# A change to a kernel

A Trainium2 kernel in Tile for eight cores. Each change is traced through the code before it is run; then its result is given, and at the end why.

## The inputs

From the reference program:

~~~python
kernel_name = 'mk_conv_preact_d1_conv_nchw128_fff1d3'
_drawn_inputs = setup_float32
def setup_float32(seed: int = 0):
    np.random.seed(seed)
    _w = jnp.asarray
    def _rec_inputs():
        import jax
        import jax.numpy as jnp
        _gk = jax.random.key(0)
        x = -0.0003972 + 0.9999 * jax.random.normal(jax.random.fold_in(_gk, 1), (64, 128, 64, 25), jnp.float32)
        return x
    x = _rec_inputs()
    def _L0_conv_setup():
        import jax, jax.numpy as jnp
        import numpy as np
        N_HEAD = 8
        key = jax.random.key(0)
        ks = jax.random.split(key, 5)
        N, C, T, V = (64, 128, 64, 25)
        x = jax.random.normal(ks[0], (N, C, T, V), dtype=jnp.float32)
        Wa = jax.random.normal(ks[1], (C, C), dtype=jnp.float32) * (1.0 / np.sqrt(C))
        ba = jax.random.normal(ks[2], (C,), dtype=jnp.float32) * 0.01
        Wp = jax.random.normal(ks[3], (C, C), dtype=jnp.float32) * (1.0 / np.sqrt(C))
        bp = jax.random.normal(ks[4], (C,), dtype=jnp.float32) * 0.01
        temp = jnp.ones((N_HEAD, 1), dtype=jnp.float32)
        denom_bias = jnp.zeros((N_HEAD, 1, 1), dtype=jnp.float32)
        return {'x': x, 'Wa': Wa, 'ba': ba, 'Wp': Wp, 'bp': bp, 'temp': temp, 'denom_bias': denom_bias}
    _L0_conv_all = _L0_conv_setup()
    _L0_conv_in = {k: v for k, v in _L0_conv_all.items() if k in ('Wa', 'ba', 'Wp', 'bp', 'temp', 'denom_bias', )}
    del _L0_conv_all
    return {
        "x": x,
        "L0_conv_Wa": _L0_conv_in["Wa"],
        "L0_conv_ba": _L0_conv_in["ba"],
        "L0_conv_Wp": _L0_conv_in["Wp"],
        "L0_conv_bp": _L0_conv_in["bp"],
        "L0_conv_temp": _L0_conv_in["temp"],
        "L0_conv_denom_bias": _L0_conv_in["denom_bias"],
    }
def setup_float32(seed=0):
    import zlib
    import numpy as np
    out = dict(_drawn_inputs(seed))
    spreads = {'L0_conv_temp': (1.0, 0.6), 'L0_conv_denom_bias': (0.0, 2.0)}
    factors = {'L0_conv_Wa': 25.622, 'L0_conv_ba': 200.0, 'L0_conv_Wp': 25.876, 'L0_conv_bp': 8.0}
    for name, (base, spread) in spreads.items():
        noise = np.random.default_rng([zlib.crc32(name.encode()), seed]).standard_normal(out[name].shape)
        drawn = base * np.exp(spread * noise) if base else spread * noise
        out[name] = jnp.asarray(drawn.astype(out[name].dtype))
    for name, factor in factors.items():
        out[name] = (out[name] * factor).astype(out[name].dtype)
    return out
def setup_inputs():
    return {k: jnp.asarray(v).astype(jnp.bfloat16) for k, v in setup_float32(0).items()}
~~~

## The kernel

This version passes the check below.

~~~python
import numpy as np
import ml_dtypes
from concourse import mybir, bass
from concourse.libnrt import PhysicalAddress, get_dma_mask_from_physical, logical_to_physical_core_id
BF = mybir.dt.bfloat16
F32 = mybir.dt.float32
F16 = mybir.dt.float16
A = mybir.AluOpType
AF = mybir.ActivationFunctionType
AX = mybir.AxisListType.X
EPS_DEN = 1e-8
NB = 13
T = 1600
HALF = [(0, 6), (6, 13)]
LO = [0, 768]
LEN = [768, 832]
RING = 4
P = 9.5
XN, W0, W1, T0, TOT1, C1, SM0, SM1, SM2, PR, TOT2, D1, Y0, O0, X0 = (
    1, 4, 1.5, 6, 9.5, 11, 14, 17, 20, 18, 21.5, 23, 25, 26, 30)
def input_shard_spec():
    return {"x": (("core_a", "core_b", "hbm"), None, None, None)}
def blk_tokens(b):
    return (1472, 1600) if b == 12 else (128 * b, 128 * b + 128)
def const_bf16():
    i = np.arange(128)
    eye = np.eye(128)
    tri = (i[:, None] <= i[None, :]).astype(np.float32)
    late = (i[:, None] >= 64).astype(np.float32)
    head = (i[:, None] // 16 == np.arange(8)[None, :]).astype(np.float32)
    cols = [eye, tri, tri * late, np.ones((128, 128)), np.ones((128, 128)) * late, head]
    return np.concatenate(cols, axis=1).astype(ml_dtypes.bfloat16)
def const_carry():
    cm = np.zeros((44, T), np.float32)
    t = np.arange(T)
    for k in range(12):
        cm[k] = cm[32 + k] = t >= 128 * (k + 1)
    return cm.astype(ml_dtypes.bfloat16)
def const_select():
    m = np.zeros((NB + 1, 8, NB, 8, 16), np.float32)
    for b in range(NB):
        for h in range(8):
            m[b, h, b, h] = -1.0
            m[NB, h, b, h] = 1.0
    return m.reshape(112, NB * 128).astype(np.float16)
def const_f32():
    i = np.arange(128)
    eye = np.eye(128)
    avg = (i[:, None] // 4 == i[None, :] // 4) * 0.25
    return np.concatenate([eye, avg, np.ones((128, 128))], axis=1).astype(np.float32)
def kernel(tc, ins, outs):
    nc = tc.nc
    ctx = nc.allow_low_precision(reason="bf16 operands of fp32 accumulations")
    with ctx:
        _kernel(tc, nc, ins, outs)
def _kernel(tc, nc, ins, outs):
    V, S, G, PE = nc.vector, nc.scalar, nc.gpsimd, nc.tensor
    xv = ins["x"].rearrange("n c t v -> n c (t v)")
    ov = outs[0].rearrange("n c t v -> n c (t v)")
    cb_d = nc.inline_tensor(const_bf16(), name="cb_d")
    sel_d = nc.inline_tensor(const_select(), name="sel_d")
    cc_d = nc.inline_tensor(const_carry(), name="cc_d")
    cf_d = nc.inline_tensor(const_f32(), name="cf_d")
    with tc.sbuf_pool(name="const", bufs=1) as cp, \
            tc.sbuf_pool(name="land", bufs=1) as lp, \
            tc.sbuf_pool(name="work", bufs=2) as wp, \
            tc.psum_pool(name="big", bufs=3) as bigp, \
            tc.psum_pool(name="sm", bufs=2) as smp:
        S.preload_act_table_set("natural_log_exp_and_others")
        xs = [cp.tile([128, T], BF, name=f"x{s}") for s in range(8)]
        land = [lp.tile([128, 7, T], BF, name=f"land{k}") for k in range(RING)]
        cb = cp.tile([128, 5 * 128 + 8], BF, name="cb")
        cf = cp.tile([128, 384], F32, name="cf")
        cm = cp.tile([44, T], BF, name="cm")
        sel = cp.tile([112, NB, 128], F16, name="sel")
        wa_n = cp.tile([128, 128], BF, name="wa_n")
        wp_n = cp.tile([128, 128], BF, name="wp_n")
        vec = cp.tile([128, 2], BF, name="vec")
        tmpb = cp.tile([128, 8], BF, name="tmpb")
        nc.sync.dma_start(out=xs[0][:], in_=xv[0])
        nc.scalar.dma_start(out=cf[:], in_=cf_d[:])
        nc.scalar.dma_start(out=cb[:], in_=cb_d[:])
        nc.sync.dma_start(out=wa_n[:], in_=ins["L0_conv_Wa"][:, :])
        nc.sync.dma_start(out=wp_n[:], in_=ins["L0_conv_Wp"][:, :])
        nc.sync.dma_start(out=vec[:, 0:1], in_=ins["L0_conv_ba"][:].unsqueeze(1))
        nc.sync.dma_start(out=vec[:, 1:2], in_=ins["L0_conv_bp"][:].unsqueeze(1))
        nc.sync.dma_start(out=tmpb[:], in_=ins["L0_conv_temp"][:, :].rearrange("h o -> o h").to_broadcast([128, 8]))
        nc.scalar.dma_start(out=cm[:], in_=cc_d[:])
        nc.scalar.dma_start(out=sel[:], in_=sel_d[:].rearrange("k (b c) -> k b c", c=128))
        for s in range(1, 8):
            nc.sync.dma_start(out=xs[s][:], in_=xv[s])
        eye, tri, tri12, ones, ones64 = (cb[:, 128 * k:128 * k + 128] for k in range(5))
        eyef, avgf, onesf = (cf[:, 128 * k:128 * k + 128] for k in range(3))
        waT = cp.tile([128, 128], BF, name="waT")
        wpT = cp.tile([128, 128], BF, name="wpT")
        tb = cp.tile([128, 8], BF, name="tb")
        bias = cp.tile([128, 2], F32, name="bias")
        t0 = smp.tile([128, 1024], BF, name="T", tag="s")
        PE.transpose(t0[:, 0:128], wa_n[:], eye)
        PE.transpose(t0[:, 128:256], wp_n[:], eye)
        V.tensor_copy(out=waT[:], in_=t0[:, 0:128])
        V.tensor_scalar(out=wpT[:], in0=t0[:, 128:256], scalar1=-1.0, scalar2=None, op0=A.mult)
        V.tensor_tensor(out=tb[:], in0=tmpb[:], in1=cb[:, 640:648], op=A.mult)
        V.tensor_copy(out=bias[:, 1:2], in_=vec[:, 1:2])
        s0 = smp.tile([128, 512], F32, name="sm", tag="s")
        PE.matmul(s0[:, 0:1], lhsT=waT[:], rhs=vec[:, 1:2], start=True, stop=True)
        V.tensor_tensor(out=bias[:, 0:1], in0=vec[:, 0:1], in1=s0[:, 0:1], op=A.subtract)
        crs = [cp.tile([44, 128], BF, name=f"cr{k}") for k in range(4)]
        for c in crs:
            V.memset(c[:], 0.0)
        epsb = cp.tile([128, 1], F32, name="epsb")
        V.memset(epsb[:], 1e-5)
        tinyb = cp.tile([128, 1], F32, name="tinyb")
        V.memset(tinyb[:], 1e-18)
        mvs = cp.tile([128, 8, 2], F32, name="mvs")
        rs = cp.tile([128, 2, 8], F32, name="rs")
        qs = [cp.tile([128, NB + 1, 8], F32, name=f"q{k}") for k in range(3)]
        for q in qs:
            V.memset(q[:, NB], 0.0)
        def stats(s):
            st = wp.tile([128, 4, 6], F32, name="st")
            for k in range(4):
                V.bn_stats(out=st[:, k], in_=xs[s][:, 400 * k:400 * k + 400])
            V.bn_aggr(out=mvs[:, s], in_=st[:])
        def finish_stats(a, z):
            n = z - a
            mean, var = mvs[:, a:z, 0], mvs[:, a:z, 1]
            m2 = wp.tile([128, 6], F32, name="m2")
            V.tensor_tensor(out=m2[:, 0:n], in0=mean, in1=mean, op=A.mult)
            V.tensor_tensor(out=var, in0=var, in1=m2[:, 0:n], op=A.add)
            p = smp.tile([128, 512], F32, name="avg", tag="s")
            PE.matmul(p[:, 0:2 * n], lhsT=avgf, rhs=mvs[:, a:z].rearrange("p s k -> p (s k)"), start=True, stop=True)
            g = wp.tile([128, 6, 2], F32, name="g")
            V.tensor_copy(out=g[:, 0:n].rearrange("p s k -> p (s k)"), in_=p[:, 0:2 * n])
            V.tensor_tensor(out=m2[:, 0:n], in0=g[:, 0:n, 0], in1=g[:, 0:n, 0], op=A.mult)
            V.tensor_tensor(out=m2[:, 0:n], in0=g[:, 0:n, 1], in1=m2[:, 0:n], op=A.subtract)
            S.activation(out=m2[:, 0:n], in_=m2[:, 0:n], func=AF.Ln, bias=epsb[:])
            S.activation(out=rs[:, 0, a:z], in_=m2[:, 0:n], func=AF.Exp, scale=-0.5)
            V.tensor_tensor(out=m2[:, 0:n], in0=g[:, 0:n, 0], in1=rs[:, 0, a:z], op=A.mult)
            V.tensor_scalar(out=rs[:, 1, a:z], in0=m2[:, 0:n], scalar1=-1.0, scalar2=bias[:, 1:2],
                            op0=A.mult, op1=A.add)
        def block_sums(stat, cr, p):
            for b in range(12):
                if b < 6:
                    PE.matmul(p[:, 128 * b:128 * b + 128], lhsT=stat[:, b], rhs=tri, start=b % 4 == 0, stop=False,
                              skip_group_check=True)
            for b in range(12):
                PE.matmul(p[:, 1008 + b:1009 + b], lhsT=stat[:, b], rhs=ones[:, 0:1], start=False, stop=False,
                          skip_group_check=True)
            tot = wp.tile([128, 12], F32, name="tot")
            V.tensor_copy(out=tot[:], in_=p[:, 1008:1020])
            sp = p[0:12, 768:896]
            PE.matmul(sp, lhsT=tot[:], rhs=eyef, start=False, stop=False, is_transpose=True, skip_group_check=True)
            V.tensor_copy(out=cr[0:12, :], in_=sp)
            V.tensor_tensor(out=cr[32:44, :], in0=sp, in1=cr[0:12, :], op=A.subtract)
        def second_half(stat):
            p = bigp.tile([128, 1024], F32, name="big")
            for b in range(6, NB):
                c0 = 128 * (b - 6)
                w = 64 if b == 12 else 128
                m = tri12[:, 64:128] if b == 12 else tri
                PE.matmul(p[:, c0:c0 + w], lhsT=stat[:, b], rhs=m, start=c0 % 512 == 0, stop=False,
                          skip_group_check=True)
            return p
        def carry(p, cr, h):
            for c0 in range(0, LEN[h], 512):
                w = min(512, LEN[h] - c0)
                PE.matmul(p[:, c0:c0 + w], lhsT=cr[:], rhs=cm[:, LO[h] + c0:LO[h] + c0 + w],
                          start=False, stop=True, skip_group_check=True)
        SL = [slice(LO[h], LO[h] + LEN[h]) for h in range(2)]
        def all_stats():
            for s in range(8):
                stats(s)
                if s < 2:
                    finish_stats(s, s + 1)
                yield 2.5 * (s + 1)
            finish_stats(2, 8)
        def sample(s):
            xn = wp.tile([128, T], BF, name="xn", bufs=4)
            eng = V if s == 0 else G
            eng.tensor_scalar(out=xn[:], in0=xs[s][:], scalar1=rs[:, 0, s:s + 1], scalar2=rs[:, 1, s:s + 1],
                              op0=A.mult, op1=A.add)
            w = wp.tile([128, T], BF, name="w", bufs=4)
            sq = wp.tile([128, T], BF, name="sq", bufs=3)
            sqT = wp.tile([128, NB, 128], BF, name="sqT")
            for h in range(2):
                yield W0 + h * W1
                p = bigp.tile([128, 1024], F32, name="big")
                for c0 in range(0, LEN[h], 512):
                    n = min(512, LEN[h] - c0)
                    PE.matmul(p[:, c0:c0 + n], lhsT=waT[:], rhs=xn[:, LO[h] + c0:LO[h] + c0 + n], start=True, stop=True)
                S.activation(out=w[:, SL[h]], in_=p[:, 0:LEN[h]], func=AF.Identity, bias=bias[:, 0:1])
                eng = V if s == 0 else G
                eng.tensor_tensor(out=sq[:, SL[h]], in0=w[:, SL[h]], in1=w[:, SL[h]], op=A.mult)
                yield T0 + h * W1
                tp = smp.tile([128, 1024], BF, name="T", tag="s")
                b0, b1 = HALF[h]
                for b in range(b0, b1):
                    a, z = blk_tokens(b)
                    PE.transpose(tp[:, 128 * (b - b0):128 * (b - b0) + 128], sq[:, a:z], eye)
                V.tensor_copy(out=sqT[:, b0:b1], in_=tp[:, 0:128 * (b1 - b0)].rearrange("p (b c) -> p b c", c=128))
            yield TOT1
            cr = crs[2 * (s % 2)]
            p = bigp.tile([128, 1024], F32, name="big")
            block_sums(sqT, cr, p)
            ratio = wp.tile([128, T], BF, name="ratio")
            for h in range(2):
                if h == 1:
                    yield C1
                    p = second_half(sqT)
                carry(p, cr, h)
                l = wp.tile([128, 832], F32, name="l")
                S.activation(out=l[:, 0:LEN[h]], in_=p[:, 0:LEN[h]], func=AF.Ln, bias=tinyb[:])
                S.activation(out=ratio[:, SL[h]], in_=l[:, 0:LEN[h]], func=AF.Exp, scale=-1.0)
                V.tensor_scalar(out=ratio[:, SL[h]], in0=ratio[:, SL[h]], scalar1=1e12, scalar2=None, op0=A.min)
                V.tensor_tensor(out=ratio[:, SL[h]], in0=ratio[:, SL[h]], in1=sq[:, SL[h]], op=A.mult)
            sq1 = wp.tile([128, NB, 128], BF, name="sq1", bufs=3)
            V.tensor_scalar(out=sq1[:], in0=sqT[:], scalar1=1.0, scalar2=None, op0=A.add)
            yield SM0
            p = smp.tile([128, 512], F32, name="sm", tag="s")
            for b in range(NB):
                a, z = blk_tokens(b)
                PE.matmul(p[:, 8 * b:8 * b + 8], lhsT=ratio[:, a:z], rhs=tb[:], start=b == 0, stop=False,
                          skip_group_check=True)
            mx = wp.tile([128, 8], F32, name="mx")
            V.tensor_reduce(out=mx[:], in_=p[:, 0:104].rearrange("p (b h) -> p h b", h=8), axis=AX, op=A.max)
            PE.matmul(p[0:8, 256:384], lhsT=mx[:], rhs=eyef, start=False, stop=False, is_transpose=True,
                      skip_group_check=True)
            m8 = wp.tile([8, 1], F32, name="m8")
            V.tensor_reduce(out=m8[:], in_=p[0:8, 256:384], axis=AX, op=A.max)
            dg = wp.tile([8, 8], F32, name="dg")
            V.tensor_scalar(out=dg[:], in0=eyef[0:8, 0:8], scalar1=m8[:], scalar2=-1.0, op0=A.mult, op1=A.mult)
            PE.matmul(p[:, 0:104].rearrange("p (b h) -> p b h", h=8), lhsT=onesf[0:8, :],
                      rhs=dg[:].unsqueeze(1).to_broadcast([8, NB, 8]), start=False, stop=True, skip_group_check=True)
            q = qs[s % 3]
            e = wp.tile([128, NB, 8], BF, name="e")
            S.activation(out=e[:].rearrange("p b h -> p (b h)"), in_=p[:, 0:104], func=AF.Exp)
            V.tensor_copy(out=q[:, 0:NB].rearrange("p b h -> p (b h)"), in_=p[:, 0:104])
            yield SM1
            p = smp.tile([128, 512], F32, name="C", tag="s")
            c = p[:, 0:112].rearrange("p (b h) -> p b h", h=8)
            PE.matmul(c[:, 0:12], lhsT=tri, rhs=e[:, 0:12], start=True, stop=False, skip_group_check=True)
            PE.matmul(c[:, 12], lhsT=tri12, rhs=e[:, 12], start=False, stop=False, skip_group_check=True)
            PE.matmul(c[:, 13], lhsT=ones64, rhs=e[:, 12], start=False, stop=False, skip_group_check=True)
            for b in range(12):
                PE.matmul(c[:, b + 1:14], lhsT=ones, rhs=e[:, b].unsqueeze(1).to_broadcast([128, 13 - b, 8]),
                          start=False, stop=b == 11, skip_group_check=True)
            ez = wp.tile([128, 8], F32, name="ez")
            V.tensor_scalar(out=ez[:], in0=c[:, 13], scalar1=EPS_DEN, scalar2=None, op0=A.mult)
            d = wp.tile([128, 14, 8], F32, name="d")
            V.tensor_tensor(out=d[:], in0=c, in1=ez[:].unsqueeze(1).to_broadcast([128, 14, 8]), op=A.add)
            S.activation(out=d[:], in_=d[:], func=AF.Ln)
            yield PR
            pr = wp.tile([128, NB, 128], BF, name="pr")
            G.tensor_tensor(out=pr[:].rearrange("p b (h d) -> p (b h) d", d=16),
                            in0=sq1[:].rearrange("p b (h d) -> p (b h) d", d=16),
                            in1=e[:].rearrange("p b h -> p (b h)").unsqueeze(2).to_broadcast([128, 104, 16]), op=A.mult)
            G.tensor_tensor(out=pr[0:1, 0].rearrange("p (h d) -> p h d", d=16),
                            in0=pr[0:1, 0].rearrange("p (h d) -> p h d", d=16),
                            in1=ez[0:1].unsqueeze(2).to_broadcast([1, 8, 16]), op=A.add)
            yield SM2
            V.tensor_tensor(out=q[:], in0=q[:], in1=d[:], op=A.add)
            p = smp.tile([128, 512], F32, name="qt", tag="s")
            PE.transpose(p[0:112, 0:128], q[:].rearrange("p b h -> p (b h)"), eyef)
            qT = wp.tile([112, 128], F16, name="qT")
            V.tensor_scalar(out=qT[:], in0=p[0:112, 0:128], scalar1=-1000.0, scalar2=None, op0=A.max)
            V.memset(q[:, NB], 0.0)
            yield TOT2
            cr = crs[2 * (s % 2) + 1]
            p = bigp.tile([128, 1024], F32, name="big")
            block_sums(pr, cr, p)
            y = wp.tile([128, T], BF, name="y")
            for h in range(2):
                if h == 1:
                    yield D1
                    p = second_half(pr)
                carry(p, cr, h)
                S.activation(out=p[:, 0:LEN[h]], in_=p[:, 0:LEN[h]], func=AF.Ln)
                b0, b1 = HALF[h]
                for b in range(b0, b1):
                    c0 = 128 * (b - b0)
                    n = 64 if b == 12 else 128
                    PE.matmul(p[:, c0:c0 + n], lhsT=sel[:, b], rhs=qT[:, 128 - n:128], start=False, stop=True,
                              skip_group_check=True)
                r = wp.tile([128, 832], BF, name="r2")
                S.activation(out=r[:, 0:LEN[h]], in_=p[:, 0:LEN[h]], func=AF.Exp, scale=-1.0)
                V.tensor_tensor(out=y[:, SL[h]], in0=r[:, 0:LEN[h]], in1=w[:, SL[h]], op=A.mult)
            for h in range(2):
                yield O0 + h * W1
                o = bigp.tile([128, 1024], F32, name="big")
                for c0 in range(0, LEN[h], 512):
                    n = min(512, LEN[h] - c0)
                    a = LO[h] + c0
                    PE.matmul(o[:, c0:c0 + n], lhsT=wpT[:], rhs=y[:, a:a + n], start=True, stop=False)
                    PE.matmul(o[:, c0:c0 + n], lhsT=eye, rhs=xn[:, a:a + n], start=False, stop=True)
                V.scalar_tensor_tensor(out=xs[s][:, SL[h]], in0=o[:, 0:LEN[h]], scalar=0.0, in1=xs[s][:, SL[h]],
                                       op0=A.max, op1=A.add)
        def exchange(cc, s, sem):
            dst_t = land[s % RING]
            for arm in tc.SwitchCoreId([mybir.EngineType.Pool, mybir.EngineType.SP], n=128):
                rank = arm.logical % 8
                base = arm.logical - rank
                phys = [logical_to_physical_core_id(base + r, arm.node_id_4, trn_type="TRN2") for r in range(8)]
                if rank == 0:
                    cc.wait_entry_barrier(synchronizes=[dst_t[:]])
                    nc.sync.dma_start(out=ov[s], in_=xs[s][:])
                    inc = sum(bin(get_dma_mask_from_physical(phys[r], phys[0])).count("1") for r in range(1, 8))
                    cc.wait_inc(sem, inc, acquire=[dst_t[:]])
                    for r in range(1, 8):
                        nc.sync.dma_start(out=ov[8 * r + s], in_=dst_t[:, r - 1])
                else:
                    dst = PhysicalAddress.from_phys(phys[0], node_id=arm.node_id_4)
                    cc.remote_dma(dst_t[:, rank - 1], xs[s][:], remote_sem=sem, pid=dst.pnc, routing_id=dst.rid,
                                  dma_engine_mask=get_dma_mask_from_physical(phys[rank], phys[0]))
        group = [list(range(8))]
        work = [(-1, 0, all_stats())] + [(P * s + XN, s, sample(s)) for s in range(8)]
        def until(time):
            while work and min(w[:2] for w in work) < (time, 0):
                k = min(range(len(work)), key=lambda k: work[k][:2])
                t, s, gen = work[k]
                off = next(gen, None)
                if off is None:
                    del work[k]
                else:
                    work[k] = (P * s + off, s, gen)
        with tc.collective(replica_groups=group, alternate_barrier_sems=True, shared_outs=[t[:] for t in land],
                           sems=RING) as cc:
            for s in range(RING):
                until(P * s + X0)
                exchange(cc, s, cc.sems[s])
        for s in range(RING, 8):
            with tc.collective(replica_groups=group, alternate_barrier_sems=True, shared_outs=[land[s % RING][:]],
                               sems=1) as cc:
                until(P * s + X0)
                exchange(cc, s, cc.sems[0])
~~~

## The check

Each version is built for the chip and then run in the instruction-level simulator with its race detector on. The run must end, and the outputs must be finite and agree with the reference within bounds. A version can fail by a data race, a semaphore race, a deadlock, NaN or inf, wrong values, a read of memory that it has not written, or a refusal by the build. The simulator fills memory that was never written with NaN and refuses most reads of bytes that still belong to an earlier tile. Tile gives a tile its slot at its first write; tiles of one tag take their slots in the order in which the code first writes them, while other ready work may be reordered; a deadlock over slots is found when the kernel is built.

## Change 1, to the kernel above

~~~diff
--- before.py
+++ after.py
@@ -16,8 +16,8 @@
 LEN = [768, 832]
 RING = 4
 P = 9.5
-XN, W0, W1, T0, TOT1, C1, SM0, SM1, SM2, PR, TOT2, D1, Y0, O0, X0 = (
-    1, 4, 1.5, 6, 9.5, 11, 14, 17, 20, 18, 21.5, 23, 25, 26, 30)
+XN, W0, W1, T0, TOT1, C1, SM0, SM1, SM2, PR, TOT2, D1, O0, X0 = (
+    0, 3, 1.5, 7, 11, 12.5, 16.5, 19.5, 23, 22, 27, 28.5, 32, 36)
 def input_shard_spec():
     return {"x": (("core_a", "core_b", "hbm"), None, None, None)}
 def blk_tokens(b):
@@ -173,10 +173,10 @@
                 stats(s)
                 if s < 2:
                     finish_stats(s, s + 1)
-                yield 2.5 * (s + 1)
+                yield 2.2 * (s + 1)
             finish_stats(2, 8)
         def sample(s):
-            xn = wp.tile([128, T], BF, name="xn", bufs=4)
+            xn = wp.tile([128, T], BF, name="xn", bufs=5)
             eng = V if s == 0 else G
             eng.tensor_scalar(out=xn[:], in0=xs[s][:], scalar1=rs[:, 0, s:s + 1], scalar2=rs[:, 1, s:s + 1],
                               op0=A.mult, op1=A.add)
@@ -214,7 +214,7 @@
                 S.activation(out=ratio[:, SL[h]], in_=l[:, 0:LEN[h]], func=AF.Exp, scale=-1.0)
                 V.tensor_scalar(out=ratio[:, SL[h]], in0=ratio[:, SL[h]], scalar1=1e12, scalar2=None, op0=A.min)
                 V.tensor_tensor(out=ratio[:, SL[h]], in0=ratio[:, SL[h]], in1=sq[:, SL[h]], op=A.mult)
-            sq1 = wp.tile([128, NB, 128], BF, name="sq1", bufs=3)
+            sq1 = wp.tile([128, NB, 128], BF, name="sq1", bufs=2)
             V.tensor_scalar(out=sq1[:], in0=sqT[:], scalar1=1.0, scalar2=None, op0=A.add)
             yield SM0
             p = smp.tile([128, 512], F32, name="sm", tag="s")
~~~

### Trace

1. The hunks, in order.
   - Hunk 1 drops the name `Y0` and gives new offsets to the other fourteen names. It touches only the order in which `until` resumes the generators and, through `X0`, where each exchange falls among them.
   - Hunk 2 changes `yield 2.5 * (s + 1)` to `2.2`, and `xn` (tag in `wp`) from `bufs=4` to `bufs=5`.
   - Hunk 3 changes `sq1` (tag in `wp`) from `bufs=3` to `bufs=2`.

2. Names. The left side lists XN, W0, W1, T0, TOT1, C1, SM0, SM1, SM2, PR, TOT2, D1, O0, X0, which is fourteen. The right side has 0, 3, 1.5, 7, 11, 12.5, 16.5, 19.5, 23, 22, 27, 28.5, 32, 36, also fourteen. No `yield` in `sample` uses `Y0`, so its removal leaves nothing undefined.

3. Is `rs` written before `xn` reads it in code order?
   - Stats start at (-1, 0): `stats(0)` and `finish_stats(0, 1)`. Sample 0 begins at (0, 0), which is later.
   - `stats(1)` and `finish_stats(1, 2)` run at 2.2, and sample 1 begins at 9.5.
   - `stats(7)` runs at 15.4, the last yield is 17.6, and then `finish_stats(2, 8)` runs. Sample 2 begins at 19 + 0 = 19.
   - 17.6 < 19, so every column of `rs` has its writer first. The tie at 11.0 between stats and sample 0's TOT1 touches unrelated data.

4. Order inside one sample.
   - The yields come as 3, 7, 4.5, 8.5, 11, 12.5, 16.5, 19.5, 22, 23, 27, 28.5, 32, 33.5. The step back to 4.5 merely makes that segment due at once. A generator keeps its own statement order, so every producer in a sample still precedes its consumer.
   - PR (22) comes before SM2 (23), as the body has them.

5. Does `sq1` with two slots hang? It is first written at the end of the C1 segment, 12.5, and last read by `G.tensor_tensor(out=pr[:]...` at 22. `sq1(s+2)` is written at 12.5 + 19 = 31.5. For s=0 that is 22 against 31.5; for s=5 and 7 it is 69.5 against 79. The old tile's reader is always earlier in code, so the slot's release depends on nothing later.

6. Longer lifetimes in the other `wp` tags, against first write of the tile that takes the slot:
   - `xn`: 0 to 33.5; the fifth successor is at 47.5.
   - `w`: 3 to 28.5; the fourth is at 41.
   - `sq`: 3 to 12.5; the third is at 31.5.
   - `sqT`: 7 to 12.5; the second is at 26.
   - `ratio`: 11 to 16.5; 30.
   - `e`: 16.5 to 22; 35.5.
   - `ez`: 19.5 to 22; 38.5. `d`: 19.5 to 23; 38.5.
   - `pr`: 22 to 28.5; 41. `qT`: 23 to 28.5; 42. `y`: 27 to 33.5; 46.
   - `tot`, `l`, `r2`, `mx`, `m8`, `dg`, `st`, `m2`, `g` live inside one segment.
   No tag wraps onto a tile that still has a reader to come.

7. PSUM. `big` has three tiles of 4 KiB per partition, six banks; tag `s` has two tiles of one bank. That fills the eight banks the Trainium skill gives, as before. Does a PSUM tile now cross a yield? At C1 and D1, `p = second_half(...)` replaces the earlier tile after its last `S.activation` or `V` read. The T, SM0, SM1, SM2 and O segments each open and finish their own tile. None crosses, so the new interleaving cannot form a slot cycle.

8. Hand-rotated buffers, where code order decides the value.
   - `qs[s % 3]`: written at 16.5, finished with its `memset` at 23; reused at 16.5 + 28.5 = 45.
   - `crs[2 * (s % 2)]`: 11 to 12.5, reused at 30. Its odd partner: 27 to 28.5, reused at 46.
   No sample overwrites another's values.

9. Exchange. `until(P * s + X0)` runs all work below 9.5s + 36, and sample s ends at 9.5s + 33.5, so `xs[s]` is final before it is sent. For s=0 that is 33.5 < 36; for s=3, 62 < 64.5; for s=7, 100 < 102.5, with all stats long done. Ring index, semaphores, increments and barriers are untouched.

10. Space: `xn` adds 1600 × 2 = 3200 bytes per partition and `sq1` frees 13 × 128 × 2 = 3328. The total falls by 128 bytes.

11. Weighing. No operand, dtype, or arithmetic changes, and no fault was found. The riskiest access is the second-slot reuse of `sq1`, closed by the PR read at 22 before the write at 31.5; next is `rs` for sample 2, closed by 17.6 < 19. The forecast is that it passes.

Verdict before the run: it passes the check (chance of passing: 94 in 100).

### Result

The version passed the check.

## Why change 1 passed

A near version read memory that it had not written, or went out of bounds:

~~~text
concourse.bass_interp.WorkerFailure: Worker process crashed during simulation: 1 (exit code 1), 2 (exit code 1), 3 (exit code 1), 4 (exit code 1), 5 (exit code 1), 6 (exit code 1), 7 (exit code 1), 8 (exit code 1)
Worker 1 raised RuntimeError: Attempt to read data for sbuf tensor rs_174 (id: 37) accessed memory that's uninitialized
(The other workers' errors are in this exception's `raised`, and on stderr.)
~~~

From that version to this one:

~~~diff
--- before.py
+++ after.py
@@ -174,5 +174,5 @@
                 if s < 2:
                     finish_stats(s, s + 1)
-                yield 2.5 * (s + 1)
+                yield 2.2 * (s + 1)
             finish_stats(2, 8)
         def sample(s):
~~~

The change starts each sample earlier: `XN` goes from 1 to 0, so sample 2 begins at 9.5 × 2 + 0 = 19. Its first statement reads `rs[:, 0, s:s + 1]` and `rs[:, 1, s:s + 1]`. Columns 2 to 7 are written only by `finish_stats(2, 8)`, which runs when `all_stats` is resumed after its eighth yield. With `yield 2.2 * (s + 1)` that is 17.6, before 19, so `until` emits the writer first.

The near version keeps `yield 2.5 * (s + 1)`. The last resumption then falls at 20, after 19, so sample 2's `tensor_scalar` is emitted before any write of columns 2 to 7. Its message, `sbuf tensor rs_174` read while `uninitialized`, fits that; the reader is likely sample 2's `xn` instruction, which the message does not name.

In the kernel before the change, sample 2 began at 20, equal to the stats. There `work[k][:2]` broke the tie: (20, 0) sorts before (20, 2).

The deciding rule comes from the code: the emission order set by `until` decides whether a write precedes the read. The message confirms what happens when it does not. The narrower `sq1` holds because its reader at 22 precedes the reuse at 31.5.

The trace in hindsight. The forecast was right. Step 3 decided it: "17.6 < 19" recounts correctly, and the near version's run confirms that this order matters.

Step 1 is false in "gives new offsets to the other fourteen names": `W1` stays 1.5, so thirteen change. Step 11 calls the `sq1` reuse "The riskiest access" and puts `rs` next; the near version's failure shows `rs` as the place that broke. The times in steps 5, 6, 8 and 9 and the 128 bytes of step 10 recount correctly. The pass settles the slot, space and exchange doubts for the simulator; nothing about a chip was run.

To carry over. When a change moves the offsets of a generator-scheduled kernel, compute the resume time of every producer outside the sample (here the last stats yield) against the first consumer's new start, ties included.
